# A change to a kernel

A Trainium2 kernel in raw Bass. Each change is traced through the code before it is run; then its result is given, and at the end why.

## The inputs

The reference program's inputs, by name, type and shape:

~~~text
x: float32 [16, 64, 128]
ctx_1024: float32 [16, 64, 128]
fside_BxSxS2_0: float32 [16, 64, 64]
mask_Bx1xS2_bf1: bool [16, 1, 64]
mask_BxS2_bf1: bool [16, 64]
L0_xattn_Wq: float32 [128, 128]
L0_xattn_bq: float32 [128]
L0_xattn_Wk: float32 [128, 128]
L0_xattn_bk: float32 [128]
L0_xattn_Wv: float32 [128, 128]
L0_xattn_bv: float32 [128]
L0_xattn_Wo: float32 [128, 128]
L0_xattn_bo: float32 [128]
L0_ffn_W_A: float32 [8, 64, 128]
L0_ffn_W_B: float32 [8, 256, 64]
L0_ffn_W_up: float32 [8, 256, 128]
L0_ffn_W_down: float32 [8, 128, 256]
L1_xattn_wq_w: float32 [128, 128]
L1_xattn_wq_b: float32 [128]
L1_xattn_wk_w: float32 [128, 128]
L1_xattn_wk_b: float32 [128]
L1_xattn_wv_w: float32 [128, 128]
L1_xattn_wv_b: float32 [128]
L1_xattn_wo_w: float32 [128, 128]
L1_xattn_wo_b: float32 [128]
L1_ffn_Wg: float32 [8, 128]
L1_ffn_W1: float32 [8, 352, 128]
L1_ffn_W2: float32 [8, 128, 352]
L1_ffn_W3: float32 [8, 352, 128]
L2_xattn_Wq: float32 [128, 1024]
L2_xattn_bq: float32 [1024]
L2_xattn_Wk: float32 [128, 1024]
L2_xattn_bk: float32 [1024]
L2_xattn_Wv: float32 [128, 1024]
L2_xattn_bv: float32 [1024]
L2_xattn_Wu: float32 [1024, 128]
L2_xattn_bu: float32 [128]
L2_ffn_router_w: float32 [128, 8]
L2_ffn_router_b: float32 [8]
L2_ffn_w1: float32 [8, 128, 512]
L2_ffn_b1: float32 [8, 512]
L2_ffn_w2: float32 [8, 512, 128]
L2_ffn_b2: float32 [8, 128]
L3_xattn_Wq: float32 [128, 128]
L3_xattn_Wk: float32 [128, 128]
L3_xattn_Wv: float32 [128, 128]
L3_xattn_Wp: float32 [128, 128]
L3_xattn_bp: float32 [128]
L3_ffn_w_gate: float32 [128, 8]
L3_ffn_c_fc: float32 [8, 128, 384]
L3_ffn_c_proj: float32 [8, 192, 128]
~~~

## The kernel

This version passes the check below. Parts that the changes do not touch are left out, as marked.

~~~python
from contextlib import ExitStack
import numpy as np
import concourse.bass as bass
from concourse import mybir
# ... lines 5 to 10 stand in the diff
AX = mybir.AxisListType
P = 128
D = 128
B, S = 16, 64
T = B * S // P
N = B * S
HALF = 512
E = 8
# ... lines 19 to 27 left out
HIDDEN = [256, 352, 512, 192]
def row_tiles(h):
    return [min(P, h - r) for r in range(0, h, P)]
# ... lines 31 to 36 stand in the diff
def columns(table, items):
    at = 0
# ... lines 39 to 42 left out
N_CONST = columns(CONSTS, [("ident", P), ("hmask8", 16), ("hmask16", 8),
                           ("tri", 64), ("before", P), ("bsel", P), ("half", 2)])
N_PARAM = columns(PARAMS, [("w0", 4 * P), ("bq0", 1), ("bk0", 1), ("bv0", 1),
# ... lines 46 to 50 left out
N_WIDE = 4 * 1024
def n_small(l):
    return T * (l if l < 3 else 2)
def build(nc, x, ctxT, gate, mask0, mask1, consts, selc, params, wide, packs, out, stages=8):
    with ExitStack() as ctx:
        def sb(name, shape, dt=F32):
            return ctx.enter_context(nc.sbuf_tensor(name, shape, dt))
        def sem(name):
# ... lines 59 to 65 stand in the diff
        stat = sb("stat", [P, T, 2])
        root = sb("root", [P, 4, T])
        xnT = sb("xnT", [P, N])
        con = sb("con", [P, N_CONST])
# ... lines 70 to 78 stand in the diff
        mbias = sb("mbias", [2, 2, T, S], BF16)
        gat = sb("gat", [P, T, S])
        cx = sb("cx", [P, T, 2, 2 * S])
        ctv = sb("ctv", [P, P])
# ... lines 83 to 104 stand in the diff
        w3 = sb("w3", [P, T, 3, E], BF16)
        keepb = sb("keepb", [P, T, E], BF16)
# ... lines 107 to 118 stand in the diff
        psA = PS[:, 4, :]
        psO = PS[:, 6, :]
        psM = PS[:, 7, :]
        psKV = PS[:, 4:6, :]
        psO2 = PS[:, 6:8, :]
        psH = PS[:, 0:4, :]
# ... lines 125 to 137 stand in the diff
            a, b = CONSTS[name]
            return con[0:rows, a:b]
        def p(name, rows=P):
            a, b = PARAMS[name]
            return par[0:rows, a:b]
        def attn_w(l, i):
            a = PARAMS[f"w{l}"][0] + i * P
# ... lines 145 to 148 left out
        n_ffn = stages // 2
# ... lines 150 to 162 left out
        def _(sp):
            sp.dma_start(X[:, :, :], x.rearrange("(t p) d -> p t d", p=P)).then_inc(s["load_x"], 16)
            a, b = PARAMS["first"]
            sp.dma_start(par[:, a:b], params[:, a:b]).then_inc(s["load_w0"], 16)
            sp.dma_start(con[:, :], consts).then_inc(s["load_con"], 16)
            sp.dma_start(mrow[:, 0, :], mask0).then_inc(s["load_mask"], 16)
            sp.dma_start(mrow[:, 1, :], mask1).then_inc(s["load_mask"], 16)
            sp.dma_start(sel[:, :], selc).then_inc(s["load_sel"], 16)
            a, b = PARAMS["rest"]
# ... lines 172 to 190 stand in the diff
            else:
                sp.wait_ge(s["x_ready"], n_ffn * T)
            sp.dma_start(out.rearrange("(t p) d -> p t d", p=P), X[:, :, :]).then_inc(s["stored"], 16)
            sp.wait_ge(s["stored"], 16)
        @block.gpsimd
        def _(pool):
            for dk in (8, 16):
                ins = pool.memset(v2[dk][:, :, :, :].rearrange("p t b c -> p (t b c)"), 0.0)
            ins.then_inc(s["zeros_ready"], 1)
            pool.wait_ge(s["load_con"], 16)
            pool.tensor_copy(identb[:, :], c("ident"))
# ... lines 202 to 207 stand in the diff
            for l in range(n_attn):
                H = HEADS[l]
                n0 = n_small(l)
                def mask_keys(t):
                    hm = c(f"hmask{DK[l]}")
                    for b in range(2):
                        if later(l, t):
                            pool.wait_ge(s["s_done" if b else "s0_done"], (l * T if b else n0) + t)
                        pool.tensor_tensor(
                            km[:, b, 0:H * S].rearrange("p (h k) -> p h k", h=H),
                            kt[:, bass.ds(t * P + b * S, S)].unsqueeze(1).to_broadcast([P, H, S]),
                            hm.unsqueeze(2).to_broadcast([P, H, S]), ALU.mult).then_inc(s["km_ready"], 1)
# ... lines 220 to 231 left out
                a = PARAMS["bo"][0] + l * P
                pool.tensor_tensor(X[:, :, :], X[:, :, :],
                                   par[:, a:a + P].unsqueeze(1).to_broadcast([P, T, P]),
                                   ALU.add).then_inc(s["bo_added"], 1)
                with pool.Fori(1, T) as i:
                    if l == 2:
# ... lines 238 to 243 stand in the diff
            pe.wait_ge(s["load_w0"], 16)
            pe.wait_ge(s["load_cx"], 16)
            def norm_transpose(k):
                for t in range(T):
                    pe.wait_ge(s["xn_ready"], T * k + t + 1)
                    mm = pe.transpose(psT2[:, t // 4, (t % 4) * P:(t % 4 + 1) * P], XC[:, t, :], c("ident"))
# ... lines 250 to 263 left out
            def small_attention(l):
# ... lines 265 to 272 left out
                def scores(t, b):
# ... lines 274 to 279 left out
                    for g in range(G):
                        mm = pe.matmul(psS[b * S:(b + 1) * S, g, :], qt[:, b * S:(b + 1) * S],
                                       km[:, b, g * 512:(g + 1) * 512], start=True, stop=(l == 3),
                                       skip_group_check=True)
# ... lines 284 to 292 left out
                def transpose_probs(t):
# ... lines 294 to 299 left out
                    src = pnorm if l == 3 else prob
# ... lines 301 to 316 left out
                def turn_output(t):
# ... lines 318 to 320 left out
                    pe.transpose(psM[:, 0:P], on[:, :], c("ident")).then_inc(s["ot_done"], 1)
# ... lines 322 to 342 left out
                pe.wait_ge(s["consts_ready"], 1)
                if l == 0:
                    pe.wait_ge(s["mbias_ready"], 1)
                steps(pe, body)
            def wide_attention():
# ... lines 348 to 434 left out
                pe.wait_ge(s["load_wide"], 16)
                pe.wait_ge(s["x_ready"], 2 * T)
# ... lines 437 to 441 left out
            def route(l):
                pe.wait_ge(s["xnT_ready"], 4 * l + 4)
                if l == 0:
# ... lines 445 to 464 stand in the diff
                                       start=True, stop=True)
                    mm.then_inc(s["route_done"], 1)
                for t in range(T):
                    mm = pe.matmul(psY[:, t // 4, (t % 4) * P:(t % 4 + 1) * P], X[:, t, :], c("ident"),
                                   start=(t % 4 == 0), stop=False, skip_group_check=True)
                mm.then_inc(s["y_started"], 1)
                if l == 3:
                    pe.wait_ge(s["cum_in"], 1)
                    pe.matmul(psW[:, 1, 0:T * E], beforeb[:, :], keepb[:, :, :].rearrange("p t e -> p (t e)"),
                              start=True, stop=False)
# ... lines 475 to 490 stand in the diff
                hidn = HIDDEN[l]
                if l == 0:
                    off = (0, hidn, 2 * hidn)
                elif l == 2:
                    off = (0, None, hidn)
                else:
                    off = (0, hidn, 2 * hidn)
                def spread(e):
                    if not (l == 0 and isinstance(e, int) and e == 0):
                        pe.wait_ge(s["xe_ready"], l * E + e)
                    for h in range(2):
# ... lines 502 to 559 stand in the diff
                    mm.then_inc(s["y_done"], 1)
                if l + 1 < n_attn and l + 1 != 2:
                    keys_values(l + 1)
                for t in range(T):
                    if t % 4 == 0:
                        pe.wait_ge(s["yT_ready"], 2 * l + 1 + t // 4)
                    mm = pe.transpose(psY[:, t // 4, (t % 4) * P:(t % 4 + 1) * P], yT[:, t * P:(t + 1) * P], c("ident"))
                    if t % 4 == 3:
                        mm.then_inc(s["xt_done"], 1)
# ... lines 569 to 583 left out
        def _(act):
            act.dma_start(cx[:, :, :, :].rearrange("p t b k -> p t (b k)"),
                          ctxT.rearrange("t p k -> p t k")).then_inc(s["load_cx"], 16)
            act.wait_ge(s["load_w0"], 16)
            def norm(k):
# ... lines 589 to 594 stand in the diff
                for h in range(2):
                    cols = slice(h * HALF, (h + 1) * HALF)
                    if l < 3:
                        act.activation(kt[:, cols], psW[:, h, :], ACT.Identity, bias=p(f"bk{l}"))
                    else:
                        act.activation(kt[:, cols], psW[:, h, :], ACT.Copy)
                if l == 0:
                    act.wait_ge(s["zeros_ready"], 1)
# ... lines 603 to 611 left out
            def probs_out(l, t, G):
                a = l * T + t
                for g in range(G):
# ... lines 615 to 617 left out
                    act.activation(probT[:, 4 * g:4 * g + 4, :].rearrange("p j q -> p (j q)"), psT2[:, g, :],
                                   ACT.Copy).then_inc(s["pt_ready"], 2 // G)
            def small_attention(l):
                H = HEADS[l]
# ... lines 622 to 639 left out
                def out_values(t):
# ... lines 641 to 644 left out
                    if l < 3:
                        act.activation(oT[:, 0, :], psM[:, 0:P], ACT.Identity, bias=p(f"bv{l}")).then_inc(s["ot_ready"], 1)
                    else:
                        act.activation(oT[:, 0, :], psM[:, 0:P], ACT.Copy).then_inc(s["ot_ready"], 1)
# ... lines 649 to 659 left out
            def wide_attention():
# ... lines 661 to 667 left out
                def values_out(t):
                    act.wait_ge(s["pv_done"], a0 + t)
                    for b in range(2):
                        act.wait_ge(s["va_done" if b else "va0_done"], t + 1)
                        act.activation(va2[:, b, :, :].rearrange("p j d -> p (j d)"), psKV[:, b, :],
                                       ACT.Copy).then_inc(s["va_ready"], 1)
                def out_values(t):
                    act.wait_ge(s["pv_done"], a0 + t + 1)
                    act.wait_ge(s["out_done"], a0 + t)
                    src = psO2[:, :, :].rearrange("p b (j q) -> p j b q", j=8)
# ... lines 678 to 689 left out
                        probs_out(2, fin, 2)
                        values_out(fin)
# ... lines 692 to 741 stand in the diff
                for h in range(2):
                    act.activation(yT[:, h * HALF:(h + 1) * HALF], psY[:, h, :], ACT.Copy).then_inc(s["yT_ready"], 1)
# ... lines 744 to 759 left out
        def _(dve):
            step = {"n": 0}
            def link(ins):
                step["n"] = step["n"] + 1
                ins.then_inc(s["dve_step"], 1)
                dve.wait_ge(s["dve_step"], step["n"])
            def add_mask_bias():
                dve.wait_ge(s["load_mask"], 32)
                dve.tensor_scalar(mbias[:, :, :, :].rearrange("b l t k -> b (l t k)"),
                                  mrow[:, :, :].rearrange("b l n -> b (l n)"), MASKED, -MASKED,
                                  ALU.mult, ALU.add).then_inc(s["mbias_ready"], 1)
            def add_to_residual(t, product):
                now = X[:, bass.ds(t, 1), :].rearrange("p a d -> p (a d)")
                link(dve.tensor_tensor(xsum[:, :], now, product, ALU.add))
                link(dve.bn_stats(bn[:, :], xsum[:, :]))
                dve.tensor_copy(bns[:, bass.ds(t, 1), :].rearrange("p a s -> p (a s)"), bn[:, :])
                dve.tensor_copy(now, xsum[:, :]).then_inc(s["resid_done"], 1)
            def norm(k):
# ... lines 778 to 780 left out
                link(ins)
# ... lines 782 to 788 stand in the diff
                if k:
                    dve.wait_ge(s["xnT_done"], 2 * k)
                for t in range(T):
                    dve.tensor_scalar(XC[:, t, :], X[:, t, :], stat[:, t, 0:1], root[:, 1, t:t + 1],
                                      ALU.subtract, ALU.mult).then_inc(s["xn_ready"], 1)
# ... lines 794 to 807 left out
            def small_attention(l):
# ... lines 809 to 811 left out
                W = H * S
                raw = psS[:, 0:G, :].rearrange("p g n -> p (g n)")
                def softmax_in(t):
                    a = a0 + t
                    dve.wait_ge(s["s_done"], a + 1)
                    src = raw
                    if l == 3:
# ... lines 819 to 822 left out
                        src = gated[:, :]
# ... lines 824 to 826 left out
                    dve.tensor_tensor(heads(diff[:, 0:W], H), heads(src, H),
                                      mx[:, 0:H].unsqueeze(2).to_broadcast([P, H, S]),
                                      ALU.subtract).then_inc(s["sub_done"], 1)
# ... lines 830 to 842 left out
                def sums(t):
# ... lines 844 to 847 left out
                    if l == 3:
                        dve.wait_ge(s["pt_done"], 2 * a)
                        dve.scalar_tensor_tensor(pnorm[:, 0:W], gated[:, :], 0.0, prob[:, 0:W],
                                                 ALU.not_equal, ALU.mult).then_inc(s["nz_ready"], 1)
# ... lines 852 to 865 left out
            def wide_attention():
# ... lines 867 to 871 left out
                def keys(t):
                    if later(0, t):
                        dve.wait_ge(s["s_done"], a0 + t)
                    for g in range(2):
                        dve.wait_ge(s["k2_done"], 2 * t + g + 1)
                        with_bias(kt2, "bk2", g).then_inc(s["k2_ready"], 1)
                def queries(t):
                    for g in range(2):
                        dve.wait_ge(s["q2_done"], 2 * t + g + 1)
                        with_bias(qt2, "bq2", g).then_inc(s["q2_ready"], 1)
                keys(0)
                def softmax_in(t):
                    a = a0 + t
                    dve.wait_ge(s["s_done"], a + 1)
                    src = psS[:, :, :].rearrange("p h (j k) -> p (h j) k", j=8)
                    link(dve.tensor_reduce(mx[:, :], src, AX.X, ALU.max))
                    dve.wait_ge(s["exp_done"], a)
                    dve.tensor_tensor(heads(diff[:, :], 16), src, mx[:, :].unsqueeze(2).to_broadcast([P, 16, S]),
                                      ALU.subtract).then_inc(s["sub_done"], 1)
                def normalise(t):
# ... lines 892 to 896 left out
                    dve.tensor_tensor(heads(pnorm[:, :], 16), heads(prob[:, :], 16),
                                      sm[:, 1, :].unsqueeze(2).to_broadcast([P, 16, S]),
                                      ALU.mult).then_inc(s["pn_ready"], 1)
# ... lines 900 to 916 left out
            def over_experts(ap):
# ... lines 918 to 926 stand in the diff
                                           p("rb2").unsqueeze(1).to_broadcast([P, T, E]), ALU.add))
                else:
                    link(dve.tensor_copy(flat(score), src))
# ... lines 930 to 935 stand in the diff
                    link(dve.tensor_reduce(rs[:, 1, :], ex[:, :, :], AX.X, ALU.add))
                    link(dve.reciprocal(rs[:, 1, :], rs[:, 1, :]))
                    link(dve.tensor_tensor(ex[:, :, :], ex[:, :, :], over_experts(rs[:, 1, :]), ALU.mult))
                    score = ex
                other = score[:, :, :].unsqueeze(2).to_broadcast([P, T, E, E])
                own = score[:, :, :].unsqueeze(3).to_broadcast([P, T, E, E])
# ... lines 942 to 964 left out
                else:
# ... lines 966 to 970 left out
                    link(dve.tensor_tensor(wts[:, :, :], ex[:, :, :], over_experts(rs[:, 1, :]), ALU.mult))
                link(dve.tensor_copy(w3[:, :, 0, :], wts[:, :, :]))
                link(dve.tensor_tensor(wres[:, 0, :, :], wts[:, :, :], w3[:, :, 0, :], ALU.subtract))
                link(dve.tensor_copy(w3[:, :, 1, :], wres[:, 0, :, :]))
                link(dve.tensor_tensor(wres[:, 1, :, :], wres[:, 0, :, :], w3[:, :, 1, :], ALU.subtract))
                dve.tensor_copy(w3[:, :, 2, :], wres[:, 1, :, :]).then_inc(s["wsplit"], 1)
# ... lines 977 to 1016 stand in the diff
                    if l + 1 < n_attn:
                        dve.wait_ge(s["x_ready"], l * T + t + 1)
                        ins = dve.bn_stats(bns[:, t, :], X[:, t, :])
# ... lines 1020 to 1059 left out
def kernel(**inputs):
# ... lines 1061 to 1064 left out
    par = np.zeros((P, N_PARAM), np.float32)
# ... lines 1066 to 1084 left out
    wide = np.zeros((P, N_WIDE), np.float32)
# ... lines 1086 to 1126 left out
    out = nc.dram_tensor("out", (N, D), F32, kind="ExternalOutput").ap()
    build(nc, aps["x"], aps["ctxT"], aps["gate"], aps["mask0"], aps["mask1"], aps["consts"], aps["selc"], aps["params"],
# ... lines 1129 to 1132 stand in the diff
~~~

## The check

Each version is built for the chip and then run in the instruction-level simulator with its race detector on. The run must end, and the outputs must be finite and agree with the reference within bounds. A version can fail by a data race, a semaphore race, a deadlock, NaN or inf, wrong values, a read of memory that it has not written, or a refusal by the build. The simulator fills memory that was never written with NaN and refuses most reads of bytes that still belong to an earlier tile. The race detector takes semaphore waits and drains, with what follows from them, as order. Queue order serves between TensorE's matmuls and transposes, except in the row-tile case below; on another engine it does not order a compute instruction's write after an earlier compute instruction's read, whatever the distance. It also counts as data races, when nothing orders them, two engines on one PSUM bank and 32-partition quadrant, reads included; two matmuls from different row tiles of one tiling mode into one bank and quadrant; and two Pool instructions in which different Q7 cores both read or both write the same 16 partitions, the cores being counted from each operand's start partition. A wait on an engine's compute instruction covers its earlier compute instructions. Most reads of SBUF or PSUM bytes last written under another tensor's name are refused, padding included.

## Change 1, to the kernel above

~~~diff
--- before.py
+++ after.py
@@ -5,6 +5,7 @@
 F32 = mybir.dt.float32
 BF16 = mybir.dt.bfloat16
 I32 = mybir.dt.int32
+F32R = mybir.dt.float32r
 U8 = mybir.dt.uint8
 ALU = mybir.AluOpType
 ACT = mybir.ActivationFunctionType
@@ -31,6 +32,8 @@
 CHUNKS = [2 * len(row_tiles(h)) for h in HIDDEN]
 CHUNK_BASE = [E * sum(CHUNKS[:l]) for l in range(LAYERS)]
 BUFS = [2, 2, 4, 2]
+RING = 4
+LAG = 2
 PACK = [HIDDEN[0] * 3, HIDDEN[1] * 2 + 3 * P, HIDDEN[2] + 4 * P + 4, HIDDEN[3] * 2 + 2 * P]
 PACK_MAX = max(PACK)
 CONSTS, PARAMS = {}, {}
@@ -59,7 +62,6 @@
             return ctx.enter_context(nc.semaphore(name))
         X = sb("X", [P, T, D])
         XC = sb("XC", [P, T, D])
-        SQ = sb("SQ", [P, T * D])
         bn = sb("bn", [P, 6])
         bns = sb("bns", [P, T, 6])
         xsum = sb("xsum", [P, P])
@@ -70,9 +72,11 @@
         sel = sb("sel", [3 * E, E * P])
         par = sb("par", [P, N_PARAM])
         wid = sb("wid", [P, N_WIDE])
+        ghT = wid[:, :].rearrange("p (k n) -> p k n", k=4)
         identb = sb("identb", [P, P], BF16)
         beforeb = sb("beforeb", [P, P], BF16)
         onesb = sb("onesb", [P, P], BF16)
+        one = sb("one", [P, 1])
         selb = sb("selb", [3 * E, E * P], BF16)
         bselb = sb("bselb", [2, P], BF16)
         mrow = sb("mrow", [2, 2, T * S], U8)
@@ -83,22 +87,27 @@
         kt = sb("kt", [P, N])
         qt = sb("qt", [P, P])
         km = sb("km", [P, 2, 1024])
+        hid = [km[:, i // 2, (i % 2) * HALF:(i % 2 + 1) * HALF] for i in range(RING)]
         v2 = {dk: sb(f"v2_{dk}", [P, T, 2, P]) for dk in (8, 16)}
         diff = sb("diff", [P, 1024])
+        yT = diff[:, :]
         gated = sb("gated", [P, 512])
-        prob = sb("prob", [P, 1024])
-        pnorm = sb("pnorm", [P, 1024])
+        probs = sb("probs", [P, 2, 1024])
+        prob, pnorm = probs[:, 0, :], probs[:, 1, :]
+        act_s = [probs[:, i // 2, (i % 2) * HALF:(i % 2 + 1) * HALF] for i in range(RING)]
         mx = sb("mx", [P, 16])
         sm = sb("sm", [P, 2, 16])
         probT = sb("probT", [P, 8, P])
         on = sb("on", [P, P])
         oT = sb("oT", [P, 8, P])
-        kt2 = sb("kt2", [P, 8, P])
-        qt2 = sb("qt2", [P, 8, P])
+        kq2 = sb("kq2", [P, 2, 1024])
+        kt2 = kq2[:, 0, :].rearrange("p (j q) -> p j q", j=8)
+        qt2 = kq2[:, 1, :].rearrange("p (j q) -> p j q", j=8)
+        xe = [kq2[:, u, :] for u in range(2)]
         va2 = sb("va2", [P, 2, 8, 64])
         R = [sb(f"r{i}", [P, T, E]) for i in range(6)]
-        cmp1 = sb("cmp1", [P, T, E, E])
-        cmp2 = sb("cmp2", [P, T, E, E])
+        cmp1, cmp2 = (oT[:, 4 * i:4 * i + 4, :].rearrange("p j q -> p (j q)")
+                      .rearrange("p (t a b) -> p t a b", a=E, b=E) for i in range(2))
         rs = sb("rs", [P, 2, T])
         wts = sb("wts", [P, T, E])
         wres = sb("wres", [P, 2, T, E])
@@ -107,12 +116,15 @@
         cumb = sb("cumb", [P, T, E], BF16)
         wT3 = sb("wT3", [3 * E, N], BF16)
         wT = sb("wT", [E, N])
-        ghT = sb("ghT", [P, 4, N])
         pack = [sb(f"pack{u}", [P, PACK_MAX]) for u in range(2)]
-        xe = [sb(f"xe{u}", [P, N]) for u in range(2)]
-        act_s = [sb(f"act_s{i}", [P, HALF]) for i in range(4)]
-        hid = [sb(f"hid{i}", [P, HALF]) for i in range(4)]
-        yT = sb("yT", [P, N])
+        whi = [sb(f"whi{u}", [P, PACK_MAX], F32R) for u in range(2)]
+        wlo = [sb(f"wlo{u}", [P, PACK_MAX], F32R) for u in range(2)]
+        xhi = sb("xhi", [P, N], F32R)
+        xlo = sb("xlo", [P, N], F32R)
+        xehi = [sb(f"xehi{u}", [P, N], F32R) for u in range(2)]
+        xelo = [sb(f"xelo{u}", [P, N], F32R) for u in range(2)]
+        hhi = [sb(f"hhi{i}", [P, HALF], F32R) for i in range(RING)]
+        hlo = [sb(f"hlo{i}", [P, HALF], F32R) for i in range(RING)]
         PS = ctx.enter_context(nc.psum_tensor("PS", [P, 8, 512], F32))
         psS = PS[:, 0:2, :]
         psT2 = PS[:, 2:4, :]
@@ -125,13 +137,14 @@
         psY = PS[:, 4:6, :]
         psW = PS[:, 6:8, :]
         names = """load_x load_cx load_con load_sel load_w0 load_par load_wide load_gate load_mask
-            pack0_loaded pack1_loaded consts_ready zeros_ready mbias_ready dve_step
+            pack0_loaded pack1_loaded consts_ready zeros_ready mbias_ready dve_step pool_step
             xn_ready xnT_done xnT_ready bo_added
             k_done v_done kv_ready q_done q_ready km_ready s0_done s_done sub_done exp_done
             pt_done pt_ready pv_done on_ready ot_done ot_ready out_done resid_done
             pn_ready nz_ready ot2_ready ctv_ready k2_done k2_ready q2_done q2_ready va0_done va_done va_ready
+            nat_done sq_ready ssq_ready xhi_ready w_ready xe_step hf_done hhi_done
             gh_done gh_ready root_ready route_done ex_in ex_done wsplit wT_done wT_ready cum_in cum_done
-            y_started wb_done xe_ready gu_done act_done h_done down_done y_done yT_ready xt_done x_ready
+            y_started w2T_done w2T_ready wb_done xe_ready gu_done act_done h_done down_done y_done yT_ready xt_done x_ready
             stored""".split()
         s = {n: sem(n) for n in names}
         def c(name, rows=P):
@@ -172,19 +185,25 @@
             sp.dma_start(par[:, a:b], params[:, a:b]).then_inc(s["load_par"], 16)
             sp.dma_start(gat[:, :, :], gate.rearrange("(t p) k -> p t k", p=P)).then_inc(s["load_gate"], 16)
             for l in range(LAYERS):
-                if l == 1:
-                    sp.dma_start(wid[:, :], wide).then_inc(s["load_wide"], 16)
                 if l < n_ffn:
                     q0 = CHUNK_BASE[l]
                     def load_pack(e, u):
                         sp.dma_start(pack[u][:, 0:PACK[l]], packs[l][e, :, :]).then_inc(s[f"pack{u}_loaded"], 16)
                     for u in range(2):
-                        if l > 0:
-                            sp.wait_ge(s["down_done"], q0)
+                        if l == 1:
+                            sp.wait_ge(s["gu_done"], q0 - (1 - u) * CHUNKS[0])
+                        elif l > 1:
+                            sp.wait_ge(s["w_ready"], l * E - 1 + u)
                         load_pack(u, u)
+                    if l == 1:
+                        sp.wait_ge(s["gu_done"], q0)
+                        sp.dma_start(wid[:, :], wide).then_inc(s["load_wide"], 16)
                     with sp.Fori(1, E // 2) as i:
                         for u in range(2):
-                            sp.wait_ge(s["down_done"], q0 + (i * 2 + (u - 1)) * CHUNKS[l])
+                            if l == 0:
+                                sp.wait_ge(s["gu_done"], (i * 2 + (u - 1)) * CHUNKS[0])
+                            else:
+                                sp.wait_ge(s["w_ready"], i * 2 + (u + l * E - 1))
                             load_pack(i * 2 + u, u)
             if stages % 2:
                 sp.wait_ge(s["resid_done"], n_attn * T)
@@ -202,6 +221,7 @@
             pool.tensor_copy(beforeb[:, :], c("before"))
             pool.tensor_copy(bselb[:, :], c("bsel", 2))
             pool.memset(onesb[:, :], 1.0)
+            pool.memset(one[:, :], 1.0)
             pool.wait_ge(s["load_sel"], 16)
             pool.tensor_copy(selb[:, :], sel[:, :]).then_inc(s["consts_ready"], 1)
             pool.wait_ge(s["load_par"], 16)
@@ -238,6 +258,24 @@
                         context(i)
                     else:
                         mask_keys(i)
+                if l >= n_ffn:
+                    continue
+                def cut_weights(e, u):
+                    pool.wait_ge(s[f"pack{u}_loaded"], (e - u) * 8 + 16 * (E // 2 * l + 1))
+                    if l or not isinstance(e, int) or e > 1:
+                        pool.wait_ge(s["down_done"], e * CHUNKS[l] + (CHUNK_BASE[l] - CHUNKS[l])
+                                     if not isinstance(e, int) or e > 1 else CHUNK_BASE[l])
+                    W = PACK[l]
+                    pool.tensor_tensor(whi[u][:, 0:W], pack[u][:, 0:W], one[:, :].to_broadcast([P, W]),
+                                       ALU.mult).then_inc(s["pool_step"], 1)
+                    pool.wait_ge(s["pool_step"], e + (l * E + 1))
+                    pool.tensor_tensor(wlo[u][:, 0:W], pack[u][:, 0:W], whi[u][:, 0:W].bitcast(F32),
+                                       ALU.subtract).then_inc(s["w_ready"], 1)
+                for u in range(2):
+                    cut_weights(u, u)
+                with pool.Fori(1, E // 2) as i:
+                    for u in range(2):
+                        cut_weights(i * 2 + u, u)
         @block.tensor
         def _(pe):
             pe.wait_ge(s["load_con"], 16)
@@ -445,20 +483,24 @@
                     pe.wait_ge(s["load_par"], 16)
                 pe.wait_ge(s["resid_done"], (l + 1) * T)
                 if l == 0:
+                    a, b = PARAMS["wa"]
+                    for t in range(T):
+                        if t == 2:
+                            pe.wait_ge(s["xhi_ready"], 1)
+                        if t >= 4:
+                            pe.wait_ge(s["sq_ready"], t - 3)
+                        pe.matmul(psH[:, t % 4, :], xnT[:, t * P:(t + 1) * P], par[:, a:b],
+                                  start=True, stop=True).then_inc(s["nat_done"], 1)
                     for k in range(4):
-                        if k >= 2:
-                            pe.wait_ge(s["gh_ready"], 2 * (k - 1))
                         for h in range(2):
-                            a = PARAMS["wa"][0] + k * P
-                            mm = pe.matmul(psH[:, (2 * k + h) % 4, :], par[:, a:a + P],
-                                           xnT[:, h * HALF:(h + 1) * HALF], start=True, stop=True)
-                        mm.then_inc(s["gh_done"], 1)
-                    pe.wait_ge(s["gh_ready"], 8)
-                    for t in range(T):
-                        for k in range(4):
-                            mm = pe.matmul(psW[:, 0, t * E + 2 * k:t * E + 2 * k + 2],
-                                           ghsq(k)[:, t * P:(t + 1) * P], c("half"), start=True, stop=True)
-                    mm.then_inc(s["route_done"], 1)
+                            c_ = 2 * k + h
+                            if c_ < 4:
+                                pe.wait_ge(s["sq_ready"], c_ + 5)
+                            if c_ >= 4:
+                                pe.wait_ge(s["gh_ready"], c_ - 3)
+                            pe.matmul(psH[:, c_ % 4, :], par[:, a + k * P:a + (k + 1) * P],
+                                      xnT[:, h * HALF:(h + 1) * HALF], start=True,
+                                      stop=True).then_inc(s["gh_done"], 1)
                 else:
                     for t in range(T):
                         mm = pe.matmul(psW[:, 0, t * E:(t + 1) * E], xnT[:, t * P:(t + 1) * P], p(f"wg{l}"),
@@ -475,16 +517,11 @@
                     pe.matmul(psW[:, 1, 0:T * E], onesb[:, :], cumb[:, :, :].rearrange("p t e -> p (t e)"),
                               start=False, stop=True).then_inc(s["cum_done"], 1)
                 pe.wait_ge(s["wsplit"], l + 1)
-                psWb = psH[:, 0, :].bitcast(BF16)
+                psWb = psW[:, 1, :].bitcast(BF16)
                 for t in range(T):
                     mm = pe.transpose(psWb[0:3 * E, t * P:(t + 1) * P],
                                       w3[:, t, :, :].rearrange("p a e -> p (a e)"), identb[:, :])
-                if l == 2:
-                    for t in range(T):
-                        mm = pe.transpose(psH[0:E, 1 + t // 4, (t % 4) * P:(t % 4 + 1) * P], wts[:, t, :], c("ident"))
                 mm.then_inc(s["wT_done"], 1)
-            def ghsq(k):
-                return [xe[0], xe[1], yT, SQ][k][:, :]
             def experts(l):
                 tiles = row_tiles(HIDDEN[l])
                 C, bufs, q0 = CHUNKS[l], BUFS[l], CHUNK_BASE[l]
@@ -502,58 +539,66 @@
                         mm = pe.matmul(psW[:, h, :], selb[:, bass.ds(e * P, P)], wT3[:, h * HALF:(h + 1) * HALF],
                                        start=True, stop=True)
                     mm.then_inc(s["wb_done"], 1)
-                def up(e, u, ch, first):
-                    i, h = ch // 2, ch % 2
-                    m = tiles[i]
+                def three(out, hi, lo, xh, xl, **flags):
+                    pe.matmul(out, hi, xh, start=flags["start"], stop=False, skip_group_check=True)
+                    pe.matmul(out, hi, xl, start=False, stop=False, skip_group_check=True)
+                    return pe.matmul(out, lo, xh, start=False, stop=flags["stop"], skip_group_check=True)
+                def up(i, k, first):
+                    u, ch = k // C, k % C
+                    e = i * 2 + u
+                    r, h = ch // 2, ch % 2
                     q = e * C + (q0 + ch)
-                    bank = ch % bufs
+                    bank = k % bufs
+                    cols = slice(h * HALF, (h + 1) * HALF)
                     if ch == 0:
-                        done = sum(16 * (E // 2) for _ in range(l))
-                        pe.wait_ge(s[f"pack{u}_loaded"], (e - u) * 8 + (done + 16))
+                        pe.wait_ge(s["w_ready"], l * E + e + 1)
                         pe.wait_ge(s["xe_ready"], l * E + e + 1)
-                    if not (first and ch < bufs):
-                        pe.wait_ge(s["h_done"], q - bufs + 1)
+                    if l == 0 and ch < 2:
+                        pe.wait_ge(s["gh_ready"], 8)
+                    if not (first and k < bufs):
+                        pe.wait_ge(s["hf_done"], q - bufs + 1)
+                    w = slice(r * P, (r + 1) * P)
                     if l == 0:
-                        mm = pe.matmul(psH[0:m, bank, :], pack[u][:, off[0] + i * P:off[0] + i * P + m],
-                                       ghT[:, bass.ds((e - u) // 2 if isinstance(e, int) else pair(e, u), 1),
-                                           h * HALF:(h + 1) * HALF],
+                        mm = pe.matmul(psH[:, bank, :], pack[u][:, w], ghT[:, bass.ds(i, 1), cols],
                                        start=True, stop=True)
                     else:
-                        mm = pe.matmul(psH[0:m, bank, :], pack[u][:, off[0] + i * P:off[0] + i * P + m],
-                                       xnT[:, h * HALF:(h + 1) * HALF], start=True, stop=True)
+                        mm = three(psH[:, bank, :], whi[u][:, w], wlo[u][:, w], xhi[:, cols], xlo[:, cols],
+                                   start=True, stop=True)
                     if l != 2:
-                        mm = pe.matmul(psH[0:m, 2 + bank, :], pack[u][:, off[1] + i * P:off[1] + i * P + m],
-                                       xe[u][:, h * HALF:(h + 1) * HALF], start=True, stop=True)
+                        w = slice(hidn + r * P, hidn + (r + 1) * P)
+                        mm = three(psH[:, 2 + bank, :], whi[u][:, w], wlo[u][:, w], xehi[u][:, cols],
+                                   xelo[u][:, cols], start=True, stop=True)
                     mm.then_inc(s["gu_done"], 1)
-                pairs = {}
-                def pair(e, u):
-                    return pairs["now"]
-                def down(e, u, ch):
-                    i, h = ch // 2, ch % 2
-                    q = e * C + (q0 + ch)
+                def down(i, k):
+                    q = (i * 2) * C + (q0 + k)
+                    k = k % (2 * C)
+                    u, ch = k // C, k % C
+                    r, h = ch // 2, ch % 2
+                    m = tiles[r]
                     pe.wait_ge(s["h_done"], q + 1)
-                    pe.matmul(psY[:, h, :], pack[u][0:tiles[i], off[2] + i * P:off[2] + (i + 1) * P],
-                              hid[ch % bufs][0:tiles[i], :], start=False, stop=False,
-                              skip_group_check=True).then_inc(s["down_done"], 1)
-                lag = bufs - 1
+                    w = slice(off[2] + r * P, off[2] + (r + 1) * P)
+                    three(psY[:, h, :], whi[u][0:m, w], wlo[u][0:m, w], hhi[k % RING][0:m, :], hlo[k % RING][0:m, :],
+                          start=False, stop=False).then_inc(s["down_done"], 1)
                 def expert_pair(i, first=False):
-                    pairs["now"] = i
-                    for u in range(2):
-                        e = i * 2 + u
-                        for ch in range(C + lag):
-                            if ch < C:
-                                up(e, u, ch, first and u == 0)
-                            if ch == 1 and not (u == 1 and isinstance(i, int) and i == E // 2 - 1):
-                                spread(e + 1)
-                            if ch >= lag:
-                                down(e, u, ch - lag)
+                    for k in range(2 * C):
+                        up(i, k, first)
+                        if k % C == 1 and not (k > C and isinstance(i, int) and i == E // 2 - 1):
+                            spread(i * 2 + k // C + 1)
+                        if not first or k >= LAG:
+                            down(i, k - LAG)
                 pe.wait_ge(s["wT_ready"], l + 1)
                 spread(0)
                 expert_pair(0, True)
                 with pe.Fori(1, E // 2 - 1) as i:
                     expert_pair(i)
                 expert_pair(E // 2 - 1)
+                for k in range(-LAG, 0):
+                    down(E // 2, k)
                 if l == 2:
+                    for t in range(T):
+                        mm = pe.transpose(psW[0:E, t // 4, (t % 4) * P:(t % 4 + 1) * P], wts[:, t, :], c("ident"))
+                    mm.then_inc(s["w2T_done"], 1)
+                    pe.wait_ge(s["w2T_ready"], 1)
                     for h in range(2):
                         mm = pe.matmul(psY[:, h, :], p("b2", E), wT[:, h * HALF:(h + 1) * HALF],
                                        start=False, stop=False, skip_group_check=True)
@@ -589,6 +634,10 @@
                 for h in range(2):
                     act.wait_ge(s["xnT_done"], 2 * k + h + 1)
                     act.activation(xnT[:, h * HALF:(h + 1) * HALF], psT2[:, h, :], ACT.Copy).then_inc(s["xnT_ready"], 1)
+                if k % 2:
+                    for h in range(2):
+                        a = act.activation(xhi[:, h * HALF:(h + 1) * HALF], psT2[:, h, :], ACT.Copy)
+                    a.then_inc(s["xhi_ready"], 1)
             def keys_values(l):
                 k, dk = (l if l < 2 else 2), DK[l]
                 act.wait_ge(s["k_done"], k + 1)
@@ -692,50 +741,66 @@
                 steps(act, body)
             def route(l):
                 if l == 0:
-                    for k in range(4):
-                        act.wait_ge(s["gh_done"], k + 1)
-                        for h in range(2):
-                            src = psH[:, (2 * k + h) % 4, :]
-                            cols = slice(h * HALF, (h + 1) * HALF)
-                            act.activation(ghT[:, k, cols], src, ACT.Copy)
-                            act.activation([xe[0], xe[1], yT, SQ][k][:, cols], src,
-                                           ACT.Square).then_inc(s["gh_ready"], 1)
-                    act.wait_ge(s["route_done"], 1)
-                    act.activation(R[2][:, :, :].rearrange("p t e -> p (t e)"), psW[:, 0, 0:T * E],
-                                   ACT.Sqrt).then_inc(s["root_ready"], 1)
+                    for t in range(T):
+                        act.wait_ge(s["nat_done"], t + 1)
+                        if t >= RING:
+                            act.wait_ge(s["ssq_ready"], t - RING + 1)
+                        act.activation(act_s[t % RING][:, :], psH[:, t % 4, :], ACT.Square).then_inc(s["sq_ready"], 1)
+                    act.wait_ge(s["ssq_ready"], T)
+                    act.activation(R[2][:, :, :].rearrange("p t e -> p (t e)"),
+                                   R[5][:, :, :].rearrange("p t e -> p (t e)"), ACT.Sqrt).then_inc(s["root_ready"], 1)
                 act.wait_ge(s["ex_in"], l + 1)
                 act.activation(R[1][:, :, :].rearrange("p t e -> p (t e)"), R[0][:, :, :].rearrange("p t e -> p (t e)"),
                                ACT.Exp).then_inc(s["ex_done"], 1)
+                if l == 0:
+                    for k in range(4):
+                        for h in range(2):
+                            act.wait_ge(s["gh_done"], 2 * k + h + 1)
+                            act.activation(ghT[:, k, h * HALF:(h + 1) * HALF], psH[:, (2 * k + h) % 4, :],
+                                           ACT.Copy).then_inc(s["gh_ready"], 1)
                 act.wait_ge(s["wT_done"], l + 1)
-                a = act.activation(wT3[:, :], psH[0:3 * E, 0, :].bitcast(BF16), ACT.Copy)
-                if l == 2:
-                    for h in range(2):
-                        a = act.activation(wT[:, h * HALF:(h + 1) * HALF], psH[0:E, 1 + h, :], ACT.Copy)
-                a.then_inc(s["wT_ready"], 1)
+                act.activation(wT3[:, :], psW[0:3 * E, 1, :].bitcast(BF16), ACT.Copy).then_inc(s["wT_ready"], 1)
             def experts(l):
                 tiles = row_tiles(HIDDEN[l])
                 C, bufs, q0 = CHUNKS[l], BUFS[l], CHUNK_BASE[l]
+                def activate(i, k, first):
+                    u, ch = k // C, k % C
+                    m = tiles[ch // 2]
+                    q = (i * 2) * C + (q0 + k)
+                    act.wait_ge(s["gu_done"], q + 1)
+                    if not (first and k < RING):
+                        act.wait_ge(s["hf_done"], q - RING + 1)
+                    dst = act_s[k % RING][0:m, :]
+                    src = psH[0:m, k % bufs, :]
+                    if l == 2:
+                        b1 = HIDDEN[2] + 4 * P + ch // 2
+                        a = act.activation(dst, src, ACT.Relu, bias=pack[u][:, b1:b1 + 1])
+                    else:
+                        a = act.activation(dst, src, ACT.Silu)
+                    a.then_inc(s["act_done"], 1)
+                def hidden_hi(i, k, first):
+                    m = tiles[(k % C) // 2]
+                    q = (i * 2) * C + (q0 + k)
+                    k = k % (2 * C)
+                    act.wait_ge(s["hf_done"], q + 1)
+                    if not (first and k < RING):
+                        act.wait_ge(s["down_done"], q - RING + 1)
+                    act.activation(hhi[k % RING][0:m, :], hid[k % RING][0:m, :], ACT.Copy).then_inc(s["hhi_done"], 1)
                 def expert_pair(i, first=False):
-                    for u in range(2):
-                        e = i * 2 + u
-                        for ch in range(C):
-                            m = tiles[ch // 2]
-                            q = e * C + (q0 + ch)
-                            act.wait_ge(s["gu_done"], q + 1)
-                            if not (first and u == 0 and ch < bufs):
-                                act.wait_ge(s["h_done"], q - bufs + 1)
-                            dst = act_s[ch % bufs][0:m, :]
-                            src = psH[0:m, ch % bufs, :]
-                            if l == 2:
-                                b1 = HIDDEN[2] + 4 * P + ch // 2
-                                a = act.activation(dst, src, ACT.Relu, bias=pack[u][:, b1:b1 + 1])
-                            else:
-                                a = act.activation(dst, src, ACT.Silu)
-                            a.then_inc(s["act_done"], 1)
+                    for k in range(2 * C):
+                        activate(i, k, first)
+                        if not first or k >= 1:
+                            hidden_hi(i, k - 1, first)
                 expert_pair(0, True)
                 with act.Fori(1, E // 2 - 1) as i:
                     expert_pair(i)
                 expert_pair(E // 2 - 1)
+                hidden_hi(E // 2, -1, False)
+                if l == 2:
+                    act.wait_ge(s["w2T_done"], 1)
+                    for h in range(2):
+                        a = act.activation(wT[:, h * HALF:(h + 1) * HALF], psW[0:E, h, :], ACT.Copy)
+                    a.then_inc(s["w2T_ready"], 1)
                 act.wait_ge(s["down_done"], q0 + E * C)
                 if l == 2:
                     act.wait_ge(s["y_done"], 1)
@@ -782,7 +847,7 @@
                 link(dve.tensor_scalar(var, stat[:, :, 1], EPS, None, ALU.add))
                 link(dve.tensor_scalar(h.bitcast(I32), var.bitcast(I32), 1, None, ALU.logical_shift_right))
                 link(dve.tensor_scalar(y.bitcast(I32), h.bitcast(I32), -1, MAGIC, ALU.mult, ALU.add))
-                for _ in range(4):
+                for _ in range(3):
                     link(dve.tensor_tensor(y2, y, y, ALU.mult))
                     link(dve.scalar_tensor_tensor(h, y2, -0.5, var, ALU.mult, ALU.mult))
                     link(dve.scalar_tensor_tensor(y, h, 1.5, y, ALU.add, ALU.mult))
@@ -918,9 +983,14 @@
                 return ap.unsqueeze(2).to_broadcast([P, T, E])
             def route(l):
                 score, top, keep = R[2], rs[:, 0, :], R[3]
-                dve.wait_ge(s["route_done"], l + 1)
+                if l:
+                    dve.wait_ge(s["route_done"], l + 1)
                 src = psW[:, 0, 0:T * E]
                 if l == 0:
+                    for t in range(T):
+                        dve.wait_ge(s["sq_ready"], t + 1)
+                        dve.tensor_reduce(R[5][:, t, :], act_s[t % RING][:, :].rearrange("p (e r) -> p e r", e=E),
+                                          AX.X, ALU.add).then_inc(s["ssq_ready"], 1)
                     dve.wait_ge(s["root_ready"], 1)
                 elif l == 2:
                     link(dve.tensor_tensor(score[:, :, :], src.rearrange("p (t e) -> p t e", t=T),
@@ -930,6 +1000,10 @@
                 link(dve.tensor_reduce(top, score[:, :, :], AX.X, ALU.max))
                 dve.tensor_tensor(R[0][:, :, :], score[:, :, :], over_experts(top),
                                   ALU.subtract).then_inc(s["ex_in"], 1)
+                dve.wait_ge(s["xhi_ready"], l + 1)
+                if l:
+                    dve.wait_ge(s["gu_done"], CHUNK_BASE[l])
+                dve.tensor_tensor(xlo[:, :], xnT[:, :], xhi[:, :].bitcast(F32), ALU.subtract)
                 dve.wait_ge(s["ex_done"], l + 1)
                 ex = R[1]
                 if l in (1, 3):
@@ -977,40 +1051,67 @@
             def experts(l):
                 tiles = row_tiles(HIDDEN[l])
                 C, bufs, q0 = CHUNKS[l], BUFS[l], CHUNK_BASE[l]
-                def weighted_input(e, u, first=False):
-                    dve.wait_ge(s["wb_done"], l * E + e + 1)
-                    if not first:
-                        dve.wait_ge(s["down_done"], q0 + (e - 1) * C)
+                def weighted_input(i, k, part, first=False):
+                    u = k % 2
+                    e = i * 2 + k
                     w = psW[:, :, :].rearrange("p g n -> p (g n)")
+                    if part == 0:
+                        dve.wait_ge(s["wb_done"], l * E + e + 1)
+                        if l == 2:
+                            if not first:
+                                dve.wait_ge(s["hf_done"], q0 + (e - 1) * C)
+                            dve.tensor_copy(xe[u][:, :], w).then_inc(s["xe_ready"], 1)
+                        else:
+                            dve.tensor_tensor(xe[u][:, :], xnT[:, :], w, ALU.mult).then_inc(s["xe_step"], 1)
+                    elif l != 2 and part == 1:
+                        dve.wait_ge(s["xe_step"], 2 * (e + E * (l if l < 3 else 2)) + 1)
+                        if not first:
+                            dve.wait_ge(s["gu_done"], q0 + (e - 1) * C)
+                        dve.tensor_copy(xehi[u][:, :], xe[u][:, :]).then_inc(s["xe_step"], 1)
+                    elif l != 2 and part == 2:
+                        dve.wait_ge(s["xe_step"], 2 * (e + E * (l if l < 3 else 2)) + 2)
+                        dve.tensor_tensor(xelo[u][:, :], xe[u][:, :], xehi[u][:, :].bitcast(F32),
+                                          ALU.subtract).then_inc(s["xe_ready"], 1)
+                def hidden(i, k, first):
+                    u, ch = k // C, k % C
+                    m = tiles[ch // 2]
+                    q = (i * 2) * C + (q0 + k)
+                    dve.wait_ge(s["act_done"], q + 1)
+                    if not (first and k < RING):
+                        dve.wait_ge(s["h_done"], q - RING + 1)
                     if l == 2:
-                        link_free = dve.tensor_copy(xe[u][:, :], w)
+                        other = xe[u][0:m, (ch % 2) * HALF:(ch % 2 + 1) * HALF]
+                        if ch == 0:
+                            dve.wait_ge(s["xe_ready"], l * E + i * 2 + u + 1)
                     else:
-                        link_free = dve.tensor_tensor(xe[u][:, :], xnT[:, :], w, ALU.mult)
-                    link_free.then_inc(s["xe_ready"], 1)
+                        other = psH[0:m, 2 + k % bufs, :]
+                    dve.tensor_tensor(hid[k % RING][0:m, :], act_s[k % RING][0:m, :], other,
+                                      ALU.mult).then_inc(s["hf_done"], 1)
+                def hidden_lo(i, k, first):
+                    m = tiles[(k % C) // 2]
+                    q = (i * 2) * C + (q0 + k)
+                    k = k % (2 * C)
+                    dve.wait_ge(s["hhi_done"], q + 1)
+                    if not (first and k < RING):
+                        dve.wait_ge(s["down_done"], q - RING + 1)
+                    dve.tensor_tensor(hlo[k % RING][0:m, :], hid[k % RING][0:m, :], hhi[k % RING][0:m, :].bitcast(F32),
+                                      ALU.subtract).then_inc(s["h_done"], 1)
                 def expert_pair(i, first=False):
-                    for u in range(2):
-                        e = i * 2 + u
-                        for ch in range(C):
-                            m = tiles[ch // 2]
-                            q = e * C + (q0 + ch)
-                            dve.wait_ge(s["act_done"], q + 1)
-                            if not (first and u == 0 and ch < bufs):
-                                dve.wait_ge(s["down_done"], q - bufs + 1)
-                            if l == 2:
-                                other = xe[u][0:m, (ch % 2) * HALF:(ch % 2 + 1) * HALF]
-                                if ch == 0:
-                                    dve.wait_ge(s["xe_ready"], l * E + e + 1)
-                            else:
-                                other = psH[0:m, 2 + ch % bufs, :]
-                            dve.tensor_tensor(hid[ch % bufs][0:m, :], act_s[ch % bufs][0:m, :], other,
-                                              ALU.mult).then_inc(s["h_done"], 1)
-                            if ch == 1 and not (u == 1 and isinstance(i, int) and i == E // 2 - 1):
-                                weighted_input(e + 1, 1 - u, first and u == 0)
-                weighted_input(0, 0, True)
+                    last = isinstance(i, int) and i == E // 2 - 1
+                    for k in range(2 * C):
+                        hidden(i, k, first)
+                        if not first or k >= 1:
+                            hidden_lo(i, k - 1, first)
+                        ch = k % C
+                        if 1 <= ch <= 3 and not (k > C and last):
+                            weighted_input(i, k // C + 1, ch - 1, first and k < C)
+                for part in range(3):
+                    weighted_input(0, 0, part, True)
                 expert_pair(0, True)
                 with dve.Fori(1, E // 2 - 1) as i:
                     expert_pair(i)
                 expert_pair(E // 2 - 1)
+                hidden_lo(E // 2, -1, False)
                 for t in range(T):
                     dve.wait_ge(s["xt_done"], 2 * l + 1 + t // 4)
                     dve.tensor_copy(X[:, t, :], psY[:, t // 4, (t % 4) * P:(t % 4 + 1) * P]).then_inc(s["x_ready"], 1)
@@ -1129,4 +1230,4 @@
           aps["wide"], [aps[f"pack{l}"] for l in range(LAYERS)], out, stages)
     r = _run(nc, [feed], core_ids=[0])
     return r.results[0]["out"].reshape(B, S, D)
-STAGES = 8
+STAGES = 6
~~~

### Trace

1. Hunks in order.
 - F32R, RING=4 and LAG=2 are added.
 - SQ is dropped. ghT becomes a view of wid; `one` is new; hid views km; yT views diff; act_s views probs; xe, kt2 and qt2 view kq2; cmp1 and cmp2 view oT.
 - whi, wlo, xhi, xlo, xehi, xelo, hhi and hlo are new. Semaphore names are added.
 - SP: pack reloads are gated by gu_done or w_ready instead of down_done; the wide load moves.
 - Pool: memset of `one`, and cut_weights.
 - PE: gate norm by nat_done/sq_ready/gh_done, transposed weights in psW bank 1, three-term matmuls, one continuous chunk pipeline, late w2T transposes.
 - ACT: xhi copy, squares, hidden_hi, wT copy. DVE: three Newton passes, ssq sums, xlo, three-part weighted_input, hidden and hidden_lo.
 - STAGES becomes 6.

2. Space. Added, beside the small `one`: whi/wlo 4*1088*4=17408, xhi/xlo 8192, xehi/xelo 16384, hhi/hlo 16384, in all 58368 bytes per partition. Removed: SQ 4096, cmp 4096, ghT 16384, separate xe 8192, act_s 8192, hid 8192, yT 4096, in all 53248. Growth is about 5 KiB. The total cannot be formed because N_PARAM's lines are left out. The views keep the owner's name, so no read crosses tensor names.

3. Does `one` reach cut_weights written? Its memset precedes the selb copy that raises consts_ready; PE waits consts_ready before attention, and Pool then passes waits on PE's s_done before the first cut. Ordered. The whi-to-wlo read waits `pool_step >= e + l*E + 1`: l=0, e=0 gives 1; l=1, e=2 gives 11, the eleventh increment. Closed.

4. whi/wlo reuse. For l=0, e=2 Pool waits `down_done >= 2*4 - 4 = 4`, expert 0 finished. e=3 needs 8, expert 1. PE reaches up(expert 2) after issuing down through k=5, so 4 is met. Expert 3's up at pair 1, k=4 needs w_ready 4, hence down_done 8, and downs 6 and 7 are issued at k=0 and k=1. No cycle.

5. Does PE/ACT/DVE hang at LAG 2? At k=3 PE needs hf_done 2, given by hidden(1), which needs act_done 2. down(1) needs h_done 2, from hidden_lo(1), done at DVE's k=2 after hhi_done 2, which ACT raises after activate(2) on gu_done 3, already issued. Expert 1's xe_ready 2 comes at k=3 of DVE, before PE's up(4) needs it. The last pair drains with down(E//2, -2) and -1. Closed.

6. PSUM at layer 0. Natural-layout products write banks 0..3; t=2 waits xhi_ready 1, after ACT has read psT2 in banks 2 and 3. t=4 waits sq_ready 1. Transposed chunks c_=0..3 wait sq_ready 5..8; c_=4 waits gh_ready 1. up's first chunks wait gh_ready 8. Banks are handed over.

7. ghT inside wid: PE reads it to the last layer-0 up, and the wide load waits `gu_done >= q0` = 32. ACT's writes precede through gh_ready. Closed. act_s[t%4] reuse waits ssq_ready t-3, fine.

8. Widths: layer 1 has hidn 352; row tile 2 reads columns 256..383 and 608..735 of 1088 cut columns, all written. The extra output rows are not read, since ACT and DVE take m=96. Layer 2 cuts all 1028 columns.

9. pack lifetime, layer by layer. At layer 0 PE reads pack[u] directly for the gate side, and SP reloads on `gu_done >= (i*2+u-1)*4`: i=1,u=0 gives 4, expert 0's ups done. Pool's cut of expert 0 preceded its up through w_ready. Closed. At layer 1 only Pool reads pack; SP waits `w_ready >= i*2+u+7`, i=1,u=0 gives 9, cut of expert 0 done. Closed. Entry to layer 2: w_ready 15 and 16, the cuts of experts 6 and 7. Closed.

10. Is Pool the only reader at layer 2? ACT's activate has `bias=pack[u][:, b1:b1 + 1]` with b1 = 512+512+ch//2, columns 1024..1027. load_pack writes 0:PACK[2] = 0:1028, so these columns are inside the reload. SP's gate for expert 2 into pack[0] is `w_ready >= 2 + (0 + 16 - 1)` = 17, which Pool raises after cutting expert 0. Nothing in that chain includes ACT.

11. Does some other edge hold the reload back? PE starts expert 0's up only after the same w_ready 17, and ACT reads the bias only after gu_done. So all eight bias reads of expert 0 lie after the event that frees the DMA, with no edge from them to SP. The middle trip i=2,u=0 waits 19, the cut of expert 2, again before expert 2's activations. The old gate on down_done covered ACT through h_done and act_done; the new one does not. pack[0] and pack[1] are both exposed. On hardware the bias of expert e+2 could replace that of e.

12. Does layer 2 run with STAGES=6? n_ffn = 6//2 = 3, so l=0,1,2 run and the reload is issued. The final store waits x_ready 24, reachable. Layer 3 is skipped, so a comparison with a full four-layer reference would also differ; the line deciding that reference is not printed.

13. Remaining places. The w2T transposes into psW follow the last spread, whose reader DVE raised xe_ready that PE waited for. wT's copy is ordered by w2T_ready. xlo waits xhi_ready and gu_done of the former layer. These close.

14. Weighing. The bias read against the pack reload in layer 2 is unordered on every schedule, and a race detector should report it before any output is compared. The shortened STAGES could give wrong values only at the end. The forecast is a data race on pack[u] between SP's DMA and ACT.

Verdict before the run: it fails with a data race (chance of passing: 4 in 100).

### Result

The version deadlocked.

~~~text
DeadlockException: Deadlock detected!
simulate(): machine quiescent with 35 timeline(s) still parked — deadlock:
  core 0 I-1430: parked on SemWait { wait: SyncWait { sync_type: semaphore, id: 163, ant_name: Some("wsplit"), wait_mode: sem_ge_imm, wait_value: Some(2), wait_reg: None }, receive_overhead_ns: 29 }
  core 0 I-301: parked on SemWait { wait: SyncWait { sync_type: semaphore, id: 176, ant_name: Some("down_done"), wait_mode: sem_ge_reg, wait_value: None, wait_reg: Some("Pool_tmp_298") }, receive_overhead_ns: 35 }
  core 0 I-3605: parked on SemWait { wait: SyncWait { sync_type: semaphore, id: 161, ant_name: Some("ex_in"), wait_mode: sem_ge_imm, wait_value: Some(2), wait_reg: None }, receive_overhead_ns: 8 }
[cut]
~~~

## Trying a fix

The message parks I-1430 on wsplit >= 2, I-3605 on ex_in >= 2 and I-301 on down_done. By the code these are PE and ACT in route(1), and Pool in cut_weights. The rest is cut. DVE raises ex_in and wsplit, and its route(1) first waits route_done >= l + 1 = 2. The change removed layer 0's route_done increment, so PE raises only 1 there. Each target must drop to l; only layers 1 and up raise it. A restored increment would signal nothing at layer 0. Steps 10 and 11 name a second fault, hidden behind this one: layer 2's pack reload needs an edge from ACT's bias reads. SP must also wait act_done, and layer 3's entry needs it too. Keeping w_ready preserves Pool's edge.

~~~diff
--- before.py
+++ after.py
@@ -195,4 +195,6 @@
                         elif l > 1:
                             sp.wait_ge(s["w_ready"], l * E - 1 + u)
+                            if l == 3:
+                                sp.wait_ge(s["act_done"], q0)
                         load_pack(u, u)
                     if l == 1:
@@ -205,4 +207,6 @@
                             else:
                                 sp.wait_ge(s["w_ready"], i * 2 + (u + l * E - 1))
+                                if l == 2:
+                                    sp.wait_ge(s["act_done"], i * 2 * CHUNKS[l] + (q0 + (u - 1) * CHUNKS[l]))
                             load_pack(i * 2 + u, u)
             if stages % 2:
@@ -985,5 +989,5 @@
                 score, top, keep = R[2], rs[:, 0, :], R[3]
                 if l:
-                    dve.wait_ge(s["route_done"], l + 1)
+                    dve.wait_ge(s["route_done"], l)
                 src = psW[:, 0, 0:T * E]
                 if l == 0:
~~~

Layer 1 raises route_done to 1 and layer 2 to 2, which the new targets match. For layer 2, i=1 and u=0 the reload waits act_done 80 + 8 = 88, the end of expert 0's activations, which need nothing from that reload, so no cycle forms. No space is added. The risks are an unseen race in layers 1 and 2, which the deadlock hid, and values compared at STAGES = 6; the reference's handling is not printed. Chance of passing: 77 in 100.

The patched version gave wrong values.

~~~text
output 0 (16, 64, 128): relative error 2.736e-01 (under 2e-2 is asked for); farthest at (1, 45, 7): 2.980431079864502 for 24.6717586517334
~~~

### A second try, on top of the first

Change 1's deadlock is gone and no race is reported; wrong values that the deadlock hid now show: relative error 0.2736 against 2e-2, with 2.98 and 24.67 printed at (1, 45, 7). The likely cause is the one that step 12 raised. The change set STAGES = 6, so n_ffn is 6 // 2 = 3 and the store waits x_ready 3 * T = 24. Layer 3's attention and experts are never computed, and X goes out after layer 2, although LAYERS packs are passed. The version that met the reference had STAGES = 8. An error this large fits an absent layer; the hi and lo terms aim at rounding only. The output needs all eight stages, so the constant has to return to 8. No printed line of the rewrite depends on 6.

~~~diff
--- before.py
+++ after.py
@@ -1235,3 +1235,3 @@
     r = _run(nc, [feed], core_ids=[0])
     return r.results[0]["out"].reshape(B, S, D)
-STAGES = 6
+STAGES = 8
~~~

Layer 3 now runs. DVE waits route_done 3, which PE raises in layers 1 to 3; xe_step starts from 32, the count left by layers 0 and 1; SP enters on w_ready 23 and 24 and act_done 144; the store waits x_ready 32. Cut columns reach 448 of 640. The space stays the same. The risks are a fault confined to layer 3, not run until now, or another value fault in layers 0 to 2. Chance of passing: 85 in 100.

The patched version passed the check.

The pass bears out `STAGES = 8`. The second try guessed at the unprinted reference, and its "Cut columns reach 448 of 640" is false: `W = PACK[l]` cuts 640, and layer 3's `down` reads up to 640. Together the edits cure the faults; no run tested the `act_done` waits alone, and nothing ran on a chip. They give up early layer 2 reloads. Copying the bias columns out of `pack` could mend that too.

## Why change 1 failed

The deciding rule is the code's arithmetic: a wait must not exceed the increments that can precede it. In the earlier kernel layer 0 also incremented, so `l + 1` matched. A chip would hang too: the Trainium skill's "Debugging Trainium Hangs" lists an unsatisfiable set of semaphore waits as a usual cause. The last run adds a second rule: the stage count must cover every layer that the reference computes.

The trace in hindsight. Step 1 listed the gate hunk by `nat_done`, `sq_ready` and `gh_done`, and omitted the deleted `route_done` increment. Step 6 checked only bank hand-over there, and no step counted `route_done`. Step 12 is wrong that "l=0,1,2 run and the reload is issued" and that the final store's x_ready 24 is reachable, since layer 1 stops at its routing; it was right that a full reference would differ.

Step 14 is wrong that the race is met first: layer 2 is never entered. Steps 9 to 11 do name a real defect by the code. No run shows it: the deadlock came before it in this version, and the first try already ordered the reload after ACT's bias reads, as the patched version does.

To carry over. When a change drops one layer's increment of a semaphore that counts across layers, recount every remaining wait on it layer by layer. An `if l:` around the wait skips one wait but does not lower the later targets. Check as well that a changed stage count still produces the output that the reference computes.
